# A change to a kernel

A Trainium2 kernel in Tile for eight cores. Each change is traced through the code before it is run; then its result is given, and at the end why.

## The inputs

From the reference program:

~~~python
kernel_name = 'mk_adj_ffn_d1_adj_r2_bdda69'
~~~

The reference program's inputs, by name, type and shape, before any split over the cores:

~~~text
x: bfloat16 [8192, 128]
adj: bfloat16 [8192, 8192]
L0_gnn_gcn_w: bfloat16 [128, 128]
L0_gnn_gcn_b: bfloat16 [128]
L0_gnn_ln_g: bfloat16 [128]
L0_gnn_ln_b: bfloat16 [128]
L0_gnn_w_in: bfloat16 [128, 512]
L0_gnn_conv_w: bfloat16 [256, 4]
L0_gnn_conv_b: bfloat16 [256]
L0_gnn_w_xp: bfloat16 [256, 40]
L0_gnn_w_dt: bfloat16 [8, 256]
L0_gnn_b_dt: bfloat16 [256]
L0_gnn_A_log: bfloat16 [256, 16]
L0_gnn_D_skip: bfloat16 [256]
L0_gnn_w_out: bfloat16 [256, 128]
L0_ffn_W_ih: bfloat16 [512, 128]
L0_ffn_W_hh: bfloat16 [512, 128]
L0_ffn_b_ih: bfloat16 [512]
L0_ffn_b_hh: bfloat16 [512]
L0_ffn_W_lin: bfloat16 [2, 128]
L0_ffn_b_lin: bfloat16 [2]
L0_ffn_fw_att: bfloat16 [1, 128]
L0_ffn_bw_att: bfloat16 [1, 128]
~~~

## The kernel

This version passes the check below. Parts that the changes do not touch are left out, as marked.

~~~python
import numpy as np
import concourse.bass as bass
from concourse import masks, mybir
A = mybir.ActivationFunctionType
O = mybir.AluOpType
BF = mybir.dt.bfloat16
F32 = mybir.dt.float32
U32 = mybir.dt.uint32
G8 = [list(range(8))]
P = 128
NSEG = 4
NITER = 6
ADJ_BUFS = 3
ON_PE = [False] * 10 + [True] * 6
HOLD = {}
GROUPS = ((0, 1), (2,), (3,))
POOL_LAG = 0.0
GATES = (0, 3, 1, 2)
LIMIT = 2.0**-6
EXP_LN = "natural_log_exp_and_others"
def input_shard_spec():
    return {}
class Stage:
    def __init__(self, work, after=(), done=None, lat=0.2, take="", free="", need="", at=0.0):
        self.work, self.after, self.done, self.lat = work, after, done, lat
        self.take, self.free, self.need, self.at = take.split(), free.split(), need.split(), at
class Planner:
    def __init__(self, start):
        self.free_at = {e: start for e in ("PE", "ACT", "DVE", "POOL", "SP", "DMA")}
        self.times = {}
        self.locked = {}
        self.streams = []
    def add(self, gen, prio, chained=True):
        st = next(gen, None)
        if st is not None:
            self.streams.append([gen, prio, 0.0, st, chained])
    def start(self, e):
        gen, prio, at, st, _ = e
        if any(k not in self.times for k in st.after):
            return None
        if any(k in self.locked for k in st.take + st.need):
            return None
        r = max([at, st.at] + [self.times[k] for k in st.after])
        return max(r, self.free_at[st.work[0][0]]), r
    def run(self):
        while self.streams:
            best = None
            for e in self.streams:
                t = self.start(e)
                if t is not None and (best is None or (t[0], e[1]) < best[0]):
                    best = ((t[0], e[1]), e, t[1])
            assert best is not None, [(e[1], e[3].after, e[3].take, e[3].need) for e in self.streams]
            _, e, r = best
            st = e[3]
            for eng, dur in st.work:
                b = max(self.free_at[eng], r)
                r = self.free_at[eng] = b + dur
                r += 0.2
            r += st.lat - 0.2
            if e[4]:
                e[2] = r
            if st.done:
                self.times[st.done] = r
            for k in st.take:
                self.locked[k] = True
            nxt = next(e[0], None)
            for k in st.free:
                self.locked.pop(k)
            if nxt is None:
                self.streams.remove(e)
            else:
                e[3] = nxt
class Kernel:
    def __init__(self, tc, ins, outs):
        self.tc, self.nc, self.ins, self.out = tc, tc.nc, ins, outs[0]
    def load_x(self, wp):
        nc = self.nc
        self.xl = wp.tile([P, 2, 2, 2, P], BF, name="xl")
        xv = self.ins["x"].rearrange("(h p r f) d -> p r h (f d)", h=2, p=P, r=8)
        for h in range(2):
            (nc.sync, nc.scalar)[h].dma_start(
                out=self.xl[:, h].rearrange("p b e d -> p (b e d)"),
                in_=xv[:, bass.ds(self.pid, 1), h].rearrange("p o f -> p (o f)"),
            )
        self.xo = wp.tile([P, NSEG, 2, P], BF, name="xo")
        self.ident = wp.tile([P, P], BF, name="ident")
        masks.make_identity(nc, self.ident[:])
        self.eps = wp.tile([P, 1], F32, name="eps")
        nc.gpsimd.memset(self.eps[:], 1e-5)
        nc.scalar.preload_act_table_set(EXP_LN)
        self.rows_in = wp.tile([16, P], BF, name="rows_in")
        nc.gpsimd.memset(self.rows_in[:], 0.0)
        self.ones_row = wp.tile([1, 512], BF, name="ones_row")
    def fetch(self, q, name, shape, src, dtype=BF):
        t = self.wp.tile(shape, dtype, name=name)
        q.dma_start(out=t[:] if len(src.shape) == len(shape) else t[:].rearrange("p a b -> p (a b)"), in_=src)
        return t
    def load_consts_early(self):
        nc, ins, get = self.nc, self.ins, self.fetch
        g = lambda k: ins["L0_gnn_" + k]
        f = lambda k: ins["L0_ffn_" + k]
        row = lambda ap: ap.unsqueeze(0)
        ac, po = nc.scalar, nc.gpsimd
        R = self.rows_in
        self.gcn_w = get(ac, "gcn_w", [P, P], g("gcn_w")[:, :])
# ... lines 106 to 113 left out
        for m in range(2):
            ac.dma_start(
                out=R[8 + 2 * m : 10 + 2 * m],
                in_=flat[bass.ds(self.pid * 256 + m * 2048, 256)].rearrange("(h l) -> h l", h=2),
            )
        self.w_in = get(po, "w_in", [P, 512], g("w_in")[:, :])
# ... lines 120 to 124 left out
    def load_consts_late(self):
        nc, ins, get = self.nc, self.ins, self.fetch
        g = lambda k: ins["L0_gnn_" + k]
        po = nc.gpsimd
        po.memset(self.ones_row[:], 1.0)
        oh = np.zeros((32, 4, 8, 16), np.float32)
# ... lines 131 to 140 left out
    def load_consts_last(self):
        nc, ins, get = self.nc, self.ins, self.fetch
        f = lambda k: ins["L0_ffn_" + k]
        row = lambda ap: ap.unsqueeze(0)
        po = nc.gpsimd
        xv = ins["x"].rearrange("(s r j p) d -> s p r j d", s=NSEG, r=8, j=2)
        for s in range(NSEG):
            yield Stage([("POOL", 0.7), ("DMA", 0.4)])
            po.dma_start(
                out=self.xo[:, s],
                in_=xv[s][:, bass.ds(self.gpid, 1)].rearrange("p r j d -> p (r j) d"),
            )
        yield Stage([("POOL", 0.7), ("DMA", 0.8)])
        self.wih = get(po, "wih", [P, 4, P], f("W_ih").rearrange("(g p) d -> p g d", p=P))
        yield Stage([("POOL", 0.7), ("DMA", 0.8)])
        self.whh = get(po, "whh", [P, 4, P], f("W_hh").rearrange("(g p) d -> p g d", p=P))
        yield Stage([("POOL", 1.0)])
        self.lb2 = self.wp.tile([2, 512], BF, name="lb2")
        po.dma_start(out=self.lb2[0:1], in_=row(f("b_ih")[:]))
        po.dma_start(out=self.lb2[1:2], in_=row(f("b_hh")[:]))
        yield Stage([("POOL", 1.0)], lat=3.0, done="last")
        self.blin = get(po, "blin", [P, 2], row(f("b_lin")[:]).to_broadcast([P, 2]))
        n = np.arange(32)
        before = (n[None, None, :] < (np.arange(4)[None, :] * 8 + np.arange(8)[:, None])[:, :, None]).astype(np.float32)
        tab = nc.inline_tensor(before.reshape(8, 128), name="before_tab")
        self.before = get(po, "before", [P, 4, 32], tab[bass.ds(self.gpid, 1), :].to_broadcast([P, P]), F32)
    def prep_vectors(self, wp, pp):
        nc = self.nc
        ps = pp.tile([P, 8, P], BF, name="tp")
        nc.tensor.transpose(ps[:, 0, 0:16], self.rows_in[:], self.ident[0:16, 0:16])
        self.vec = wp.tile([P, 16], F32, name="vec")
        nc.scalar.activation(self.vec[:], ps[:, 0, 0:16], A.Copy)
        place = dict(ln_g=(0, 1), ln_b=(1, 1), D=(2, 2), fw=(4, 1), bw=(5, 1), W0=(6, 1), W1=(7, 1), alog=(8, 4))
        self.v = {k: self.vec[:, a : a + w] for k, (a, w) in place.items()}
    def prep_weights(self, wp, pp):
        nc = self.nc
        w_xp = self.w_xp
        self.wk = wp.tile([P, 4, 256], BF, name="wk")
        for h in range(2):
            cs = pp.tile([P, 512], F32, name="rep")
# ... lines 181 to 188 left out
        ps = pp.tile([P, 8, P], BF, name="tp")
        for m in range(2):
            nc.tensor.transpose(ps[0:8, m], w_xp[:, m, 0:8], self.ident[:])
        xpT = wp.tile([8, 2, P], BF, name="xpT")
        nc.vector.tensor_copy(xpT[:], ps[0:8, 0:2])
        self.wc = wp.tile([P, 2, 256], BF, name="wc")
        pw = pp.tile([P, 512], F32, name="misc", bufs=1)
# ... lines 196 to 198 left out
        self.Aneg = wp.tile([P, 4], F32, name="Aneg")
        nc.scalar.activation(self.Aneg[:], self.v["alog"], A.Exp)
        nc.vector.tensor_scalar(self.Aneg[:], self.Aneg[:], -1.0, None, O.mult)
    def prep_lstm(self, wp, pp):
        nc = self.nc
        self.wihT = wp.tile([P, 4, P], BF, name="wihT")
        self.whhT = wp.tile([P, 4, P], BF, name="whhT")
        for key, dst in (("wih", self.wihT), ("whh", self.whhT)):
            yield Stage([("PE", 0.25), ("ACT", 0.5)], after=["last"], need="tp")
            src = getattr(self, key)
            ps = pp.tile([P, 8, P], BF, name="tp")
            for k in range(4):
                nc.tensor.transpose(ps[:, k], src[:, GATES[k]], self.ident[:])
            nc.scalar.activation(dst[:], ps[:, 0:4], A.Copy)
        yield Stage([("POOL", 1.0)])
        e = nc.gpsimd
        self.ones_col = wp.tile([P, 1], BF, name="ones_col")
        e.memset(self.ones_col[:], 1.0)
        self.ones2 = wp.tile([2, 512], BF, name="ones2")
        e.memset(self.ones2[:], 1.0)
        self.thr = wp.tile([P, 1], F32, name="thr")
        e.tensor_sub(self.thr[:], self.blin[:, 0:1], self.blin[:, 1:2])
        self.fmb = wp.tile([P, 1], F32, name="fmb")
        e.tensor_sub(self.fmb[:], self.v["fw"], self.v["bw"])
        nfw = wp.tile([P, 1], F32, name="nfw")
        e.tensor_scalar(nfw[:], self.v["fw"], -1.0, None, O.mult)
        self.diag = {}
        for key, sc in (("2", 2.0), ("nfw", nfw[:]), ("fmb", self.fmb[:])):
            yield Stage([("POOL", 0.65)])
            t = wp.tile([P, P], BF, name="diag" + key)
            e.tensor_scalar(t[:], self.ident[:], sc, None, O.mult)
            self.diag[key] = t
        yield Stage([("POOL", 0.5)])
        self.coef = wp.tile([P, 4, 32], F32, name="coef")
        e.tensor_scalar(self.coef[:], self.before[:], self.fmb[:], self.v["bw"], O.mult, O.add)
        yield Stage([("POOL", 0.9)], done="plstm")
        self.W1c = wp.tile([P, P], BF, name="W1c")
        e.tensor_copy(self.W1c[:], self.v["W1"].to_broadcast([P, P]))
        self.W0c = wp.tile([P, P], BF, name="W0c")
        e.tensor_scalar(self.W0c[:], self.v["W0"].to_broadcast([P, P]), -1.0, None, O.mult)
    def rstd(self, out, var):
        nc = self.nc
        nc.scalar.activation(out, var, A.Ln, bias=self.eps[:])
        nc.scalar.activation(out, out, A.Exp, scale=-0.5)
    def norm_x(self, sp, dst):
# ... lines 244 to 246 left out
        mine = sp.tile([P, 8, P], BF, name="xn_mine", bufs=1)
        mv = sp.tile([P, 8, 2], F32, name="mv", bufs=1)
        rs = sp.tile([P, 8], F32, name="rs8", bufs=1)
        with tc.collective(replica_groups=G8, shared_outs=[dst[:, 0], dst[:, 1]], sems=2) as cc:
            for h in range(2):
                sl = slice(4 * h, 4 * h + 4)
                for i in range(4 * h, 4 * h + 4):
                    st = sp.tile([P, 6], F32, name="st", bufs=4)
# ... lines 255 to 257 left out
            for h in range(2):
                sl = slice(4 * h, 4 * h + 4)
                for i in range(4 * h, 4 * h + 4):
                    (nc.gpsimd if i % 4 == 3 else nc.vector).tensor_scalar(
                        mine[:, i], xl[:, i], mv[:, i, 0:1], rs[:, i : i + 1], O.subtract, O.mult
                    )
                n = cc.remote_dma_broadcast_einops(
                    dv[:, h], mine[:, sl].rearrange("p i d -> p (i d)"), remote_sem=cc.sems[h],
                    repeat="R p f -> S p R f",
                )
            for h in range(2):
                cc.wait_inc(cc.sems[h], n, acquire=[dst[:, h]])
    def load_adj(self, n):
        nc = self.nc
        s, j, h = n // 4, n // 2 % 2, n % 2
        cols = slice(h * 4096, h * 4096 + 4096)
        raw = self.pools["adj"].tile([P, 4096], BF, name="raw")
        if ON_PE[n]:
            av = self.ins["adj"].rearrange("(s r j p) k -> s j r p k", s=NSEG, r=8, j=2)
            nc.sync.dma_start(
                out=raw[:], in_=av[s][j][bass.ds(self.pid, 1), :, cols].rearrange("r p k -> (r p) k")
            )
        else:
            av = self.ins["adj"].rearrange("(s r j g p) k -> s j r p g k", s=NSEG, r=8, j=2, g=4)
            for a in range(4):
                lo = h * 4096 + a * 1024
                nc.sync.dma_start(
                    out=raw[32 * a : 32 * a + 32].rearrange("p (g k) -> p g k", g=4),
                    in_=av[s][j][bass.ds(self.pid, 1), :, :, lo : lo + 1024].rearrange("r p g k -> (r p) g k"),
                )
        self.raws[n] = raw
    def adj_loads(self):
        for n in range(ADJ_BUFS, 16):
            yield Stage(
                [("SP", 0.4 if ON_PE[n] else 1.6), ("DMA", 3.18)],
                after=["flip%d" % (n - ADJ_BUFS)] + ([HOLD[n]] if n in HOLD else []),
                done="raw%d" % n, lat=2.6,
            )
            self.load_adj(n)
    def adj_flips(self):
        nc = self.nc
        unit = 0
        for n in range(16):
            after = ["raw%d" % n] + (["used%d" % (n - 3)] if n >= 3 else [])
            if ON_PE[n]:
                for i in range(4):
# ... lines 304 to 306 left out
                    if i == 0:
                        raw = self.raws.pop(n)
                        aT = self.aTs[n] = self.pools["adjT"].tile([P, 4096], BF, name="aT")
                        rv = raw[:].rearrange("p (k b e) -> p b e k", b=16, e=2)
                    ps = self.pools["psum"].tile([P, 8, P], BF, name="tp")
# ... lines 312 to 325 left out
            else:
                for i in range(2):
                    yield Stage([("DVE", 1.2)], after=after, done="half%d.%d" % (n, i))
                    if i == 0:
                        raw = self.raws.pop(n)
                        aT = self.aTs[n] = self.pools["adjT"].tile([P, 4096], BF, name="aT")
# ... lines 332 to 339 left out
    def adj_products(self):
        nc = self.nc
        for n in range(16):
            blk, h = n // 2, n % 2
            for i in range(4):
# ... lines 345 to 347 left out
                if h + i == 0:
                    agg = self.pools["psum"].tile([P, P], F32, name="agg", bufs=1)
# ... lines 350 to 358 left out
                if last:
                    yield Stage([("ACT", 0.25)], after=["used%d" % n], done="agg%d" % blk)
                    aggT = self.pools["work"].tile([P, P], BF, name="aggT", bufs=4)
                    nc.scalar.activation(aggT[:], agg[:], A.Copy)
                    self.plan.add(self.rows(blk, aggT), -1)
    def rows(self, b, aggT):
# ... lines 365 to 367 left out
        if j == 0:
            self.hT[s] = self.pools["seg"].tile([P, 4 + 256], BF, name="hT")
        hT = self.hT[s]
        yield Stage([("PE", 0.25)], after=["agg%d" % b], take="misc rows%d" % (b % 3))
        hp = pp.tile([P, 512], F32, name="misc", bufs=1)
# ... lines 373 to 375 left out
        hr = sp.tile([P, P], F32, name="hr", bufs=3)
        nc.scalar.activation(hr[:], hp[:, 0:P], A.Relu)
        yield Stage([("DVE", 0.5)])
        st = sp.tile([P, 6], F32, name="st", bufs=4)
        mv = sp.tile([P, 2], F32, name="mv1", bufs=3)
# ... lines 381 to 383 left out
        rs = sp.tile([P, 1], F32, name="rs1", bufs=3)
        self.rstd(rs[:], mv[:, 1:2])
        yield Stage([("DVE", 0.3)])
        hn = sp.tile([P, P], BF, name="hn", bufs=3)
        nc.vector.tensor_scalar(hn[:], hr[:], mv[:, 0:1], rs[:], O.subtract, O.mult)
        yield Stage([("PE", 0.1)], take="tp")
        ps = pp.tile([P, 8, P], BF, name="tp")
# ... lines 391 to 397 left out
    def front(self, s):
# ... lines 399 to 404 left out
        edge = seg.tile([P, 9, 4], BF, name="edge")
        if s == 0:
            nc.vector.memset(edge[:, 0], 0.0)
        else:
            nc.gpsimd.tensor_copy(edge[:, 0], self.last_edge[:, 8])
        with tc.collective(replica_groups=G8, shared_outs=[edge[:, 1:9]], sems=1) as cc:
            (r,) = cc.sems
            n = cc.remote_dma_broadcast_einops(
                edge[:, 1:9], hT[:, 256:260], remote_sem=r, repeat="R p c -> S p R c"
            )
            cc.wait_inc(r, n, acquire=[edge[:, 1:9]])
        yield Stage([("POOL", 0.2)])
        nc.gpsimd.tensor_copy(hT[:, 0:4], edge[:, bass.ds(self.gpid, 1)].rearrange("p o c -> p (o c)"))
        self.last_edge = edge
        yield Stage([("PE", 1.8)])
        sz = seg.tile([P, 2, 256], BF, name="sz")
        u = sp.tile([P, 2, 256], BF, name="u")
        flat = lambda t: t[:].rearrange("p m t -> p (m t)")
        zp = pp.tile([P, 512], F32, name="fr")
# ... lines 424 to 431 left out
        xc = pp.tile([P, 512], F32, name="fr")
# ... lines 433 to 442 left out
        dp = pp.tile([P, 512], F32, name="fr")
# ... lines 444 to 448 left out
        bc = pp.tile([P, 512], F32, name="fr")
# ... lines 450 to 452 left out
        sf = sp.tile([P, 512], F32, name="sf", bufs=1)
# ... lines 454 to 457 left out
        bcs = sp.tile([32, 256], BF, name="bcs")
        nc.scalar.activation(bcs[:], bc[0:32, 0:256], A.Copy)
        yield Stage([("DVE", 1.2)])
        dd = sp.tile([P, 2, 2, 256], BF, name="dd", bufs=1)
        half = lambda t: t[:].rearrange("p (m t) -> p m t", m=2)
        nc.vector.tensor_tensor(dd[:, :, 0], half(sf), half(dp), O.max)
        nc.vector.tensor_mul(dd[:, :, 1], dd[:, :, 0], u[:])
        yield Stage([("POOL", 1.2), ("DMA", 1.1)], lat=2.2, done="sent%d" % s, free="front")
        uds = seg.tile([P, 2, 256], BF, name="uds")
        rx = self.pools["dram"].tile([32, 2, 8, 256], BF, name="rx")
        bca = self.pools["dram"].tile([32, 8, 256], BF, name="bca")
        with tc.collective(replica_groups=G8, shared_outs=[rx[:], bca[:]], sems=1) as cc:
            (sem,) = cc.sems
            n = 0
            for m in range(2):
                n += cc.remote_dma_broadcast_einops(
                    rx[m * 16 : m * 16 + 16], dd[:, m], remote_sem=sem, rearrange="R (S q) v t -> S q v R t"
                )
            n += cc.remote_dma_broadcast_einops(bca[:], bcs[:], remote_sem=sem, repeat="R p t -> S p R t")
            cc.wait_inc(sem, n, acquire=[rx[:], bca[:]])
        self.ready[s] = (rx, bca, sz, uds)
        self.plan.add(self.scan_loads(s), 1, False)
# ... lines 480 to 484 left out
    def scan_loads(self, s):
        nc = self.nc
        rx, bca, _, _ = self.ready[s]
        sp = self.pools["scan"]
        T = 2048
        old = ["scan%d.1" % (4 * s - 5)] if s >= 2 else []
        yield Stage([("SP", 0.4), ("DMA", 0.4)], after=["sent%d" % s] + old, done="dt%d" % s, lat=2.2)
        dt = sp.tile([32, T], BF, name="dt")
        nc.sync.dma_start(out=dt[:], in_=rx[:, 0].rearrange("c r t -> c (r t)"))
        rep = {}
        self.reps[s] = (dt, rep)
        for key, lo in (("B", 0), ("C", 16)):
            yield Stage([("SP", 0.6), ("DMA", 1.6)], after=["sent%d" % s] + old, done="%s%d" % (key, s), lat=2.2)
            rep[key] = sp.tile([P, T], BF, name=key + "rep")
            nc.sync.dma_start(
# ... lines 500 to 502 left out
    def dtu_loads(self):
        for i in range(4 * NSEG):
            s, t = i // 4, i % 4
            after = ["sent%d" % s] + (["scan%d.1" % (i - 3)] if i >= 3 else [])
            yield Stage([("SP", 0.6), ("DMA", 1.6)], after=after, done="dtu%d" % i, lat=2.2)
            dtu = self.pools["scan"].tile([P, 2048], BF, name="dtu", bufs=3)
            self.nc.sync.dma_start(
                out=dtu[:],
                in_=self.ready[s][0][8 * t : 8 * t + 8, 1]
                .rearrange("c r t -> c (r t)").unsqueeze(1).to_broadcast([8, 16, 2048]),
            )
            self.dtus[i] = dtu
    def decays(self):
        nc = self.nc
        for i in range(4 * NSEG):
            s, t = i // 4, i % 4
            for c in range(4):
                after = ["dt%d" % s] + (["scan%d.1" % (i - 2)] if i >= 2 else [])
                n = 4 * i + c
                if n >= 2:
                    after.append("rep%d" % (n - 2))
                yield Stage([("PE", 0.3)], after=after, done="one%d" % n)
                dt = self.reps[s][0]
                if c == 0:
                    dA = self.dAs[i] = self.pools["scan"].tile([P, 2048], F32, name="dA")
                ps = self.pools["psum"].tile([P, 512], F32, name="rep")
# ... lines 529 to 533 left out
    def inputs(self):
        for k in range(8 * NSEG):
            i, c = k // 2, k % 2
            after = ["dtu%d" % i, "B%d" % (i // 4)] + []
            on_pool = k >= 2 and self.plan.free_at["POOL"] < self.plan.free_at["DVE"] + POOL_LAG
            yield Stage([("POOL", 2.15)] if on_pool else [("DVE", 0.61)], after=after, done="mul%d.%d" % (i, c))
            dtu, B = self.dtus[i], self.reps[i // 4][1]["B"]
            sl = slice(c * 1024, c * 1024 + 1024)
            (self.nc.gpsimd if on_pool else self.nc.vector).tensor_mul(dtu[:, sl], dtu[:, sl], B[:, sl])
    def scans(self):
        nc = self.nc
        sp = self.pools["scan"]
        for i in range(4 * NSEG):
            s, t = i // 4, i % 4
            for c in range(2):
                after = ["mul%d.%d" % (i, c), "dA%d.%d" % (i, c), "C%d" % s]
                if s and t >= 2:
                    after.append("sum%d" % (s - 1))
                yield Stage([("DVE", 2.22)], after=after, done="scan%d.%d" % (i, c))
                if c == 0:
                    h = sp.tile([P, 2048], BF, name="h")
                    hc = sp.tile([P, 2048], BF, name="hc", bufs=6)
                    self.chs.setdefault(s, []).append(hc)
                sl = slice(c * 1024, c * 1024 + 1024)
                init = h[:, 1023:1024] if c else (0.0 if s == 0 else self.state[:, t : t + 1])
                nc.vector.tensor_tensor_scan(
                    h[:, sl], self.dAs[i][:, sl], self.dtus[i][:, sl], init, O.mult, O.add
                )
                self.plan.add(self.outputs(i, c, h, hc), 2)
    def outputs(self, i, c, h, hc):
        nc = self.nc
        s, t = i // 4, i % 4
        on_dve = self.plan.free_at["POOL"] > self.plan.free_at["DVE"] + 3.0
        yield Stage(
            [("DVE", 0.62)] if on_dve else [("POOL", 2.15)], after=["scan%d.%d" % (i, c)], done="hc%d.%d" % (i, c)
        )
        sl = slice(c * 1024, c * 1024 + 1024)
        eng = nc.vector if on_dve else nc.gpsimd
        if c == 1 and s < NSEG - 1:
            eng.tensor_copy(self.state[:, t : t + 1], h[:, 2047:2048])
        eng.tensor_mul(hc[:, sl], h[:, sl], self.reps[s][1]["C"][:, sl])
        if t == 3 and c == 1:
            self.plan.add(self.back(s), 1)
    def tp_tile(self, s):
        pp = self.pools["psum"]
        return pp.tile([P, 8, P], BF, name="misc", bufs=1) if s == NSEG - 1 else pp.tile([P, 8, P], BF, name="tp")
    def rstd_dve(self, out, var):
        v = self.nc.vector
        sp = self.pools["work"]
        I32 = mybir.dt.int32
        vh = sp.tile([P, 2], F32, name="vh", bufs=1)
        t = sp.tile([P, 2], F32, name="nt", bufs=1)
# ... lines 586 to 589 left out
        for _ in range(2):
# ... lines 591 to 593 left out
    def back(self, s):
        nc, tc = self.nc, self.tc
        sp, pp, seg = self.pools["work"], self.pools["psum"], self.pools["seg"]
        _, _, sz, uds = self.ready[s]
        ch = self.chs.pop(s)
        hcs = ["hc%d.%d" % (4 * s + t, c) for t in range(4) for c in range(2)]
        yield Stage([("PE", 1.9)], after=hcs + ["uds%d" % s], take="misc")
        yp = pp.tile([P, 512], F32, name="misc", bufs=1)
        for b in range(16):
            for t in range(4):
                nc.tensor.matmul(
                    yp[:, b * 32 : b * 32 + 32], ch[t][:, b * P : b * P + P], self.ohT[:, t], start=t == 0, stop=t == 3
                )
        yield Stage([("ACT", 0.6)], done="sum%d" % s, free="misc")
        ys = sp.tile([P, 8, 2, 32], BF, name="ys", bufs=1)
        nc.scalar.activation(ys[:].rearrange("p r j c -> p (r j c)"), yp[:], A.Copy)
        yield Stage([("POOL", 1.0), ("DMA", 0.4)], lat=2.2, done="y%d" % s)
        yT = sp.tile([P, 8, 2, 32], BF, name="yT", bufs=1)
        with tc.collective(replica_groups=G8, shared_outs=[yT[:]], sems=1) as cc:
            (sem,) = cc.sems
            n = cc.remote_dma_broadcast_einops(
                yT[:].rearrange("p r j c -> p r (j c)"),
                ys[:].rearrange("p r j c -> p r (j c)"),
                remote_sem=sem,
                rearrange="R p S f -> S p R f",
            )
            cc.wait_inc(sem, n, acquire=[yT[:]])
        yield Stage([("POOL", 1.2)])
        tmp = sp.tile([P, 2, 2, P], BF, name="tmp", bufs=1)
        for m in range(2):
            for j in range(2):
                nc.gpsimd.tensor_copy(
                    tmp[:, m, j].rearrange("p (r q) -> p r q", r=8), yT[:, :, j, m * 16 : m * 16 + 16]
                )
# ... lines 628 to 633 left out
        y2 = sp.tile([P, 2, 256], BF, name="y2")
# ... lines 635 to 638 left out
        both = sp.tile([P, 2, 2, P], BF, name="both")
        x2 = pp.tile([P, 512], F32, name="misc", bufs=1)
        mv = sp.tile([P, 2, 2], F32, name="mv2")
        rs = sp.tile([P, 2], F32, name="rs2")
        for j in range(2):
# ... lines 644 to 647 left out
            st = sp.tile([P, 6], F32, name="st", bufs=4)
# ... lines 649 to 653 left out
        else:
            self.rstd(rs[:], mv[:, :, 1])
        nc.scalar.activation(both[:, 0], x2[:, 0:256].rearrange("p (j d) -> p j d", j=2), A.Copy)
        yield Stage([("DVE", 0.6)], free="misc")
        for j in range(2):
# ... lines 659 to 669 left out
    def tail_storage(self):
        yield Stage([("POOL", 1.0)], after=["flip15", "agg7"], done="arena")
        nc = self.nc
        adj, adjT = self.pools["adj"], self.pools["adjT"]
        arenas = [adj.tile([P, 4096], BF, name="raw") for _ in range(3)]
        arenas += [adjT.tile([P, 4096], BF, name="aT") for _ in range(2)]
        used = [0] * 5
        def take(k, n, dt=BF):
            w = 2 if dt is F32 else 1
            ap = arenas[k][:, used[k] : used[k] + n * w]
            used[k] += n * w
            assert used[k] <= 4096
            return ap.bitcast(F32) if dt is F32 else ap
        v = self.t = {}
        v["io"] = take(0, 2048).rearrange("p (s g t) -> p s g t", s=4, g=2)
        v["sf"] = take(0, 1024, F32).rearrange("p (s t) -> p s t", s=4)
        v["tg"] = take(1, 1024).rearrange("p (s t) -> p s t", s=4)
        v["th"] = take(1, 1024).rearrange("p (s t) -> p s t", s=4)
        v["H"] = take(1, 2048).rearrange("p (k s t) -> p k s t", k=2, s=4)
        v["w"] = take(2, 1024).rearrange("p (s t) -> p s t", s=4)
        v["inc"] = take(2, 1024).rearrange("p (s t) -> p s t", s=4)
        v["c"] = take(4, 1028, F32).rearrange("p (s t) -> p s t", s=4)
        v["D"] = take(3, 2056).rearrange("p (k s t) -> p k s t", k=2, s=4)
        v["E"] = [take(3, 66, F32).rearrange("p (r v) -> p r v", v=2) for _ in range(NITER - 1)]
        v["tot"] = take(3, 4, F32)
        v["tots"] = take(3, 32, F32)
        v["m8"] = take(3, 128, F32)
        v["err"] = take(3, 5, F32)
        v["errs"] = take(3, 40, F32)
        v["bad"] = take(3, 1, F32)
        v["gap"] = take(3, 8, F32).rearrange("p (s v) -> p s v", v=2)
        v["off"] = take(3, 4, F32)
        v["cb"] = take(2, 512).rearrange("p (s t) -> p s t", s=4)
        v["one"] = take(2, 256)
        v["res"] = take(4, 1024).rearrange("p (s j d) -> p s j d", s=4, j=2)
        nc.gpsimd.memset(v["D"][:, 1, :, 0:1], 0.0)
        nc.gpsimd.memset(v["one"], 1.0)
        for E in v["E"]:
            nc.gpsimd.memset(E[:, 0:1], 0.0)
        self.G = {}
    def gate_banks(self, s):
        pp = self.pools["psum"]
        tags = (("fr", "fr"), ("rep", "rep"), ("tp", "tp"), ("agg", "misc"))[s]
        one = dict(agg=1, misc=1)
        self.G[s] = [pp.tile([P, 2, 256], F32, name=t, **({"bufs": 1} if t in one else {})) for t in tags]
        return self.G[s]
    def lstm(self, s):
        nc = self.nc
        free = (["sent3"], ["dA15.1"], ["xT2"], ["sum3"])[s]
        for it in range(NITER):
            yield Stage(
                [("PE", 1.7 if it == 0 else 0.85)], need="tp" if it == 0 else "",
                after=["arena", "plstm", "xT%d" % s, "dA15.1", "xT2"] + free
                + (["e%d.%d" % (s, it - 2)] if it >= 2 else []),
            )
            t = self.t
            k = it % 2
            if it == 0:
                G = self.gate_banks(s)
            for g in (3, 2, 0, 1):
                o = G[g // 2][:, g % 2]
                if it == 0:
# ... lines 732 to 764 left out
    def exchange(self, group):
        nc, tc = self.nc, self.tc
        lo, n = group[0], len(group)
        sl = slice(lo, lo + n)
        for it in range(NITER - 1):
            yield Stage([("POOL", 1.2)], after=["y3"] + ["H%d.%d" % (s, it) for s in group], done="x%d.%d" % (lo, it), lat=0.7)
            for s in group:
                self.plan.times["x%d.%d" % (s, it)] = self.plan.times["x%d.%d" % (lo, it)]
            t = self.t
            E = t["E"]
            h = t["D"][:, 1, sl, 256:257] if it == 0 else t["H"][:, it % 2, sl, 255:256]
            nc.gpsimd.tensor_copy(t["c"][:, sl, 256:257], h)
            dst = E[it][:, 1 + 8 * lo : 1 + 8 * lo + 8 * n].rearrange("p (s r) v -> p s r v", s=n)
            with tc.collective(replica_groups=G8, shared_outs=[dst], sems=1) as cc:
                (sem,) = cc.sems
                m = cc.remote_dma_broadcast_einops(
                    dst, t["c"][:, sl, 255:257], remote_sem=sem, repeat="R p s v -> S p s R v"
                )
                cc.wait_inc(sem, m, acquire=[dst])
            if it > NITER - 3:
                continue
            yield Stage(
                [("POOL", 0.2)], after=["x%d.%d" % (q, it) for q in range(max(lo - 1, 0), lo + 1)],
                done="e%d.%d" % (lo, it),
            )
            for s in group:
                self.plan.times["e%d.%d" % (s, it)] = self.plan.times["e%d.%d" % (lo, it)]
            before = lambda e: e[:, bass.DynSlice(self.gpid + 8 * lo, n, step=8), 1:2]
            out = t["D"][:, it % 2, sl, 0:1]
            if it:
                nc.gpsimd.tensor_sub(out, before(E[it]), before(E[it - 1]))
            else:
                nc.gpsimd.tensor_copy(out, before(E[it]))
    def attention(self, s):
        nc = self.nc
        t = self.t
        G = self.G[s]
        H = t["H"][:, (NITER - 1) % 2, s]
# ... lines 803 to 805 left out
        nc.tensor.matmul(lg, self.W0c[:], H, start=False, stop=True)
        yield Stage([("DVE", 0.45)], done="tot%d" % s)
        nc.vector.scalar_tensor_tensor(
            t["w"][:, s], lg, self.thr[:], H, O.is_gt, O.mult, accum_out=t["tot"][:, s : s + 1]
        )
        yield Stage([("DVE", 0.65)])
        nc.vector.tensor_tensor_scan(t["inc"][:, s], t["one"], t["w"][:, s], 0.0, O.mult, O.add)
        yield Stage([("PE", 0.7)], done="po%d" % s)
        po = G[1]
# ... lines 815 to 827 left out
    def verdict(self):
        nc, tc = self.nc, self.tc
        last = NITER - 1
        biggest = lambda out, x: nc.vector.tensor_reduce(
            out=out, in_=x, axis=mybir.AxisListType.X, op=O.max, apply_absolute_value=True
        )
        for s in range(4):
            yield Stage([("DVE", 0.35)], after=["H%d.%d" % (s, last)] + ["tot%d" % k for k in range(4)])
            t = self.t
            biggest(t["err"][:, s : s + 1], t["D"][:, 1 - last % 2, s, 1:257])
        yield Stage([("POOL", 0.4)])
        own = lambda it, v: t["E"][it][:, bass.DynSlice(self.gpid + 1, 4, step=8), v : v + 1]
        nc.gpsimd.tensor_sub(t["gap"][:, :, 0:1], t["c"][:, :, 255:256], own(last - 1, 0))
        nc.gpsimd.tensor_sub(t["gap"][:, :, 1:2], t["H"][:, last % 2, :, 255:256], own(last - 2, 1))
        yield Stage([("DVE", 0.1)])
        biggest(t["err"][:, 4:5], t["gap"].rearrange("p s v -> p (s v)"))
        yield Stage([("POOL", 0.8)], lat=3.0)
        errs = t["errs"].rearrange("p (r e) -> p r e", r=8)
        with tc.collective(replica_groups=G8, shared_outs=[errs], sems=1) as cc:
            (sem,) = cc.sems
            m = cc.remote_dma_broadcast_einops(errs, t["err"], remote_sem=sem, repeat="R p e -> S p R e")
            cc.wait_inc(sem, m, acquire=[errs])
        yield Stage([("DVE", 0.3), ("PE", 0.1), ("DVE", 0.1)])
        nc.vector.reduce_max(t["bad"], t["errs"], axis=mybir.AxisListType.X)
        bad = self.wp.tile([P, 1], BF, name="bad")
        nc.vector.tensor_scalar(bad[:], t["bad"], LIMIT, None, O.is_gt)
        ps = self.G[0][0][:, 0]
        nc.tensor.matmul(ps[0:1, 0:1], bad[:], self.ones_col[:], start=True, stop=True)
        self.flag = self.wp.tile([1, 1], mybir.dt.int32, name="flag")
        nc.vector.tensor_copy(self.flag[:], ps[0:1, 0:1])
    def finish(self):
        nc, tc = self.nc, self.tc
        yield Stage([("POOL", 0.9)], after=["tot%d" % s for s in range(4)], lat=1.8)
        t = self.t
        tv = t["tots"]
        dst = tv.rearrange("p (s r) -> p s r", r=8)
        with tc.collective(replica_groups=G8, shared_outs=[dst], sems=1) as cc:
            (sem,) = cc.sems
            m = cc.remote_dma_broadcast_einops(dst, t["tot"], remote_sem=sem, repeat="R p s -> S p s R")
            cc.wait_inc(sem, m, acquire=[dst])
        q = [self.pools["scan"].tile([P, 2048], BF, name="hc", bufs=6) for _ in range(4)]
        yield Stage([("DVE", 1.0)])
        m8 = t["m8"].rearrange("p (s r) -> p s r", s=4)
        nc.vector.tensor_mul(m8, tv.unsqueeze(1).to_broadcast([P, 4, 32]), self.coef[:])
        nc.vector.reduce_sum(t["off"], m8, axis=mybir.AxisListType.X)
        nc.vector.tensor_copy(t["cb"], t["off"].unsqueeze(2).to_broadcast([P, 4, P]))
        for s in range(4):
            yield Stage([("PE", 0.15)], after=["po%d" % s])
            po = self.G[s][1]
            for j in range(2):
                nc.tensor.matmul(
                    po[:, j, 0:P], t["cb"][:, s], self.ident[:], start=False, stop=True, skip_group_check=True
                )
            yield Stage([("DVE" if s % 2 else "ACT", 0.35)], done="res%d" % s)
            if s % 2:
                nc.vector.tensor_copy(t["res"][:, s], po[:, :, 0:P])
            else:
                nc.scalar.activation(t["res"][:, s], po[:, :, 0:P], A.Copy)
        yield Stage([("POOL", 1.0), ("DMA", 6)])
        fin = [x[:].rearrange("p (r f) -> p r f", r=8) for x in q]
        with tc.collective(replica_groups=G8, shared_outs=fin, sems=4) as cc:
            for s in range(4):
                m = cc.remote_dma_broadcast_einops(
                    fin[s], t["res"][:, s].rearrange("p j d -> p (j d)"), remote_sem=cc.sems[s], repeat="R p f -> S p R f"
                )
            for s in range(4):
                cc.wait_inc(cc.sems[s], m, acquire=[fin[s]])
        for s in range(4):
            yield Stage([("SP", 0.5), ("DMA", 1.6)])
            nc.sync.dma_start(
                out=self.out[s * 2048 : s * 2048 + 2048].rearrange("(r p j) d -> p r (j d)", r=8, j=2), in_=fin[s]
            )
    def sequential(self):
        nc, tc = self.nc, self.tc
        N, U = 8192, 16
        with tc.sbuf_pool(name="seq", bufs=1) as qp, tc.sbuf_pool(name="step", bufs=2) as sp:
            H = qp.tile([P, N], BF, name="Hs")
            w = qp.tile([P, N], BF, name="ws")
            inc = qp.tile([P, N], BF, name="incs")
            x2 = qp.tile([P, N], BF, name="x2s")
            c = qp.tile([P, 1], F32, name="cs")
            h = qp.tile([P, 1], BF, name="hs")
            nc.vector.memset(c[:], 0.0)
            nc.vector.memset(h[:], 0.0)
            for s in range(NSEG):
                dst = x2[:, s * 2048 : s * 2048 + 2048].rearrange("p (r t) -> p r t", r=8)
                with tc.collective(replica_groups=G8, shared_outs=[dst], sems=1) as cc:
                    (sem,) = cc.sems
                    n = cc.remote_dma_broadcast_einops(dst, self.xT[:, s, 0], remote_sem=sem, repeat="R p t -> S p R t")
                    cc.wait_inc(sem, n, acquire=[dst])
            xn = qp.tile([P, N], BF, name="xns")
            mean = qp.tile([P, P], BF, name="means")
            nc.vector.memset(mean[:], 1.0 / P)
            with tc.psum_pool(name="lnp", bufs=2) as pp:
                for b in range(N // 512):
                    sl = slice(b * 512, b * 512 + 512)
                    mu = pp.tile([P, 512], F32, name="mu")
                    nc.tensor.matmul(mu[:], mean[:], x2[:, sl], start=True, stop=True)
                    d = sp.tile([P, 512], F32, name="ds")
                    nc.vector.tensor_sub(d[:], x2[:, sl], mu[:])
                    sq = sp.tile([P, 512], BF, name="sqs")
                    nc.vector.tensor_mul(sq[:], d[:], d[:])
                    var = pp.tile([P, 512], F32, name="var")
                    nc.tensor.matmul(var[:], mean[:], sq[:], start=True, stop=True)
                    rs = sp.tile([P, 512], F32, name="rss")
                    self.rstd(rs[:], var[:])
                    nc.vector.tensor_mul(xn[:, sl], d[:], rs[:])
            with tc.psum_pool(name="seqp", bufs=2) as pp:
                with tc.For_i(0, N // U, 1) as i:
                    xc = sp.tile([P, U], BF, name="xc")
                    nc.vector.tensor_copy(xc[:], xn[:, bass.ds(i * U, U)])
                    g = pp.tile([P, U, 4], F32, name="g")
# ... lines 940 to 946 left out
                    hc = sp.tile([P, U], BF, name="hcs")
                    for u in range(U):
                        prev = hc[:, u - 1 : u] if u else h[:]
                        for k in range(4):
                            nc.tensor.matmul(
                                g[:, u, k : k + 1], self.whhT[:, k], prev, start=False, stop=True, skip_group_check=True
                            )
                        a = sp.tile([P, 4], F32, name="a")
# ... lines 955 to 958 left out
                        th = sp.tile([P, 1], F32, name="ths")
                        nc.scalar.activation(th[:], c[:], A.Tanh)
                        nc.vector.tensor_mul(hc[:, u : u + 1], th[:], a[:, 1:2])
                    nc.vector.tensor_copy(h[:], hc[:, U - 1 : U])
                    nc.vector.tensor_copy(H[:, bass.ds(i * U, U)], hc[:])
                tot = qp.tile([P, 32], F32, name="tots")
                one = qp.tile([P, 256], BF, name="ones")
                nc.vector.memset(one[:], 1.0)
                for b in range(32):
                    sl = slice(b * 256, b * 256 + 256)
                    ps = pp.tile([P, 256], F32, name="lg")
                    nc.tensor.matmul(ps[:], self.W1c[:], H[:, sl], start=True, stop=False)
                    nc.tensor.matmul(ps[:], self.W0c[:], H[:, sl], start=False, stop=True)
                    nc.vector.scalar_tensor_tensor(
                        w[:, sl], ps[:], self.thr[:], H[:, sl], O.is_gt, O.mult, accum_out=tot[:, b : b + 1]
                    )
                    nc.vector.tensor_tensor_scan(inc[:, sl], one[:], w[:, sl], 0.0, O.mult, O.add)
                off = qp.tile([P, 32], F32, name="offs")
                al = qp.tile([P, 1], F32, name="als")
                nc.vector.tensor_tensor_scan(off[:], one[:, 0:32], tot[:], 0.0, O.mult, O.add)
                nc.vector.tensor_mul(al[:], off[:, 31:32], self.v["bw"])
                nc.vector.tensor_sub(off[:], off[:], tot[:])
                nc.vector.tensor_scalar(off[:], off[:], self.fmb[:], al[:], O.mult, O.add)
                for b in range(64):
                    sl = slice(b * P, b * P + P)
                    cb = sp.tile([P, P], BF, name="cbs")
                    nc.vector.tensor_copy(cb[:], off[:, b // 2 : b // 2 + 1].to_broadcast([P, P]))
                    po = pp.tile([P, P], F32, name="pos")
# ... lines 987 to 992 left out
                    res = sp.tile([P, P], BF, name="ress")
                    nc.vector.tensor_copy(res[:], po[:])
                    nc.sync.dma_start(out=self.out[sl, :], in_=res[:])
    def prep(self, wp, pp):
        yield Stage([("PE", 0.1), ("ACT", 0.1)], at=19.0)
        self.prep_vectors(wp, pp)
        yield Stage([("PE", 1.0), ("DVE", 2.2), ("ACT", 0.1)], at=20.0, need="tp misc")
        self.prep_weights(wp, pp)
    def pipeline(self, wp, pp):
        plan = self.plan = Planner(18.0)
        plan.free_at["DMA"] = 27.6
        plan.free_at["POOL"] = 21.0
        plan.times["xn0"], plan.times["xn1"] = 25.5, 30.0
        for n in range(ADJ_BUFS):
            plan.times["raw%d" % n] = (18.0, 21.0, 26.0)[n]
        self.load_consts_late()
        plan.add(self.prep(wp, pp), 2)
        plan.add(self.adj_loads(), 6, False)
        plan.add(self.adj_flips(), 1.5, False)
        plan.add(self.adj_products(), 1.5, False)
        plan.add(self.decays(), 1, False)
        plan.add(self.inputs(), 0, False)
        plan.add(self.dtu_loads(), 1, False)
        plan.add(self.scans(), 2, False)
        plan.add(self.load_consts_last(), 9)
        plan.add(self.prep_lstm(wp, pp), 9)
        plan.add(self.tail_storage(), 3)
        for n in range(NSEG):
            plan.add(self.lstm(n), 3 - (n == 3))
        for group in GROUPS:
            plan.add(self.exchange(group), 2)
        plan.add(self.verdict(), 5)
        plan.add(self.finish(), 3)
        plan.run()
    def run(self):
        nc, tc = self.nc, self.tc
        self.pid = nc.partition_id()
        self.vpid = self.gpid = self.pid
        self.aTs = {}
        self.raws, self.hT, self.ready, self.reps, self.dtus, self.dAs, self.chs = {}, {}, {}, {}, {}, {}, {}
        with tc.sbuf_pool(name="w", bufs=1) as wp:
            self.xT = wp.tile([P, NSEG, 2, 256], BF, name="xT")
            self.state = wp.tile([P, 4], F32, name="state")
            with (
                tc.sbuf_pool(name="xn", bufs=1) as xp,
                tc.sbuf_pool(name="adj", bufs=ADJ_BUFS) as ap,
                tc.sbuf_pool(name="adjT", bufs=3) as atp,
                tc.sbuf_pool(name="work", bufs=2) as sp,
                tc.sbuf_pool(name="seg", bufs=4) as seg,
                tc.sbuf_pool(name="scan", bufs=2) as scp,
                tc.tile_pool(name="dram", bufs=2, space=bass.MemoryType.DRAM) as dp,
                tc.psum_pool(name="ps", bufs=2) as pp,
                tc.manual_schedule(),
            ):
                self.pools = dict(adj=ap, adjT=atp, work=sp, seg=seg, scan=scp, dram=dp, psum=pp)
                self.xn = xp.tile([P, 2, 16, 2, P], BF, name="xn")
                self.wp = wp
                self.load_x(wp)
                self.load_consts_early()
                for n in range(ADJ_BUFS):
                    self.load_adj(n)
                self.norm_x(sp, self.xn)
                self.pipeline(wp, pp)
            again = nc.values_load(self.flag[0:1, 0:1], min_val=0, max_val=P)
            with tc.If(again > 0):
                self.sequential()
def kernel(tc, ins, outs):
    Kernel(tc, ins, outs).run()
~~~

## The check

Each version is built for the chip and then run in the instruction-level simulator with its race detector on. The run must end, and the outputs must be finite and agree with the reference within bounds. A version can fail by a data race, a semaphore race, a deadlock, NaN or inf, wrong values, a read of memory that it has not written, or a refusal by the build. The simulator fills memory that was never written with NaN and refuses most reads of bytes that still belong to an earlier tile. Tile gives a tile its slot at its first write; tiles of one tag take their slots in the order in which the code first writes them, while other ready work may be reordered; a deadlock over slots is found when the kernel is built.

## Change 1, to the kernel above

~~~diff
--- before.py
+++ after.py
@@ -1,6 +1,7 @@
 import numpy as np
 import concourse.bass as bass
 from concourse import masks, mybir
+from concourse.libnrt import PhysicalAddress, get_dma_mask_from_physical, logical_to_physical_core_id
 A = mybir.ActivationFunctionType
 O = mybir.AluOpType
 BF = mybir.dt.bfloat16
@@ -701,7 +702,6 @@
         v["off"] = take(3, 4, F32)
         v["cb"] = take(2, 512).rearrange("p (s t) -> p s t", s=4)
         v["one"] = take(2, 256)
-        v["res"] = take(4, 1024).rearrange("p (s j d) -> p s j d", s=4, j=2)
         nc.gpsimd.memset(v["D"][:, 1, :, 0:1], 0.0)
         nc.gpsimd.memset(v["one"], 1.0)
         for E in v["E"]:
@@ -871,6 +871,7 @@
         nc.vector.tensor_mul(m8, tv.unsqueeze(1).to_broadcast([P, 4, 32]), self.coef[:])
         nc.vector.reduce_sum(t["off"], m8, axis=mybir.AxisListType.X)
         nc.vector.tensor_copy(t["cb"], t["off"].unsqueeze(2).to_broadcast([P, 4, P]))
+        fin = [x[:].rearrange("p (r f) -> p r f", r=8) for x in q]
         for s in range(4):
             yield Stage([("PE", 0.15)], after=["po%d" % s])
             po = self.G[s][1]
@@ -880,18 +881,29 @@
                 )
             yield Stage([("DVE" if s % 2 else "ACT", 0.35)], done="res%d" % s)
             if s % 2:
-                nc.vector.tensor_copy(t["res"][:, s], po[:, :, 0:P])
+                nc.vector.tensor_copy(fin[s][:, 0].rearrange("p (j d) -> p j d", j=2), po[:, :, 0:P])
             else:
-                nc.scalar.activation(t["res"][:, s], po[:, :, 0:P], A.Copy)
+                nc.scalar.activation(fin[s][:, 0].rearrange("p (j d) -> p j d", j=2), po[:, :, 0:P], A.Copy)
         yield Stage([("POOL", 1.0), ("DMA", 6)])
-        fin = [x[:].rearrange("p (r f) -> p r f", r=8) for x in q]
-        with tc.collective(replica_groups=G8, shared_outs=fin, sems=4) as cc:
-            for s in range(4):
-                m = cc.remote_dma_broadcast_einops(
-                    fin[s], t["res"][:, s].rearrange("p j d -> p (j d)"), remote_sem=cc.sems[s], repeat="R p f -> S p R f"
-                )
-            for s in range(4):
-                cc.wait_inc(cc.sems[s], m, acquire=[fin[s]])
+        with tc.collective(replica_groups=G8, shared_outs=fin, sems=5) as cc:
+            came, passed = cc.sems[:4], cc.sems[4]
+            done = cc.remote_sem_update_broadcast(passed).ins
+            for arm in tc.SwitchCoreId([mybir.EngineType.Pool]):
+                rank = arm.logical % 8
+                home = arm.logical - rank
+                phys = [logical_to_physical_core_id(home + r, arm.node_id_4, trn_type="TRN2") for r in range(8)]
+                reach = [get_dma_mask_from_physical(phys[r], phys[0]) for r in range(8)]
+                if rank:
+                    to = PhysicalAddress.from_phys(phys[0], node_id=arm.node_id_4)
+                    for s in range(4):
+                        cc.remote_dma(
+                            fin[s][:, rank], fin[s][:, 0], remote_sem=came[s],
+                            pid=to.pnc, routing_id=to.rid, dma_engine_mask=reach[rank],
+                        )
+                else:
+                    for s in range(4):
+                        cc.wait_inc(came[s], sum(m.bit_count() for m in reach[1:]), acquire=[fin[s]])
+            cc.wait_inc(passed, done.remote_sem_inc(), acquire=fin)
         for s in range(4):
             yield Stage([("SP", 0.5), ("DMA", 1.6)])
             nc.sync.dma_start(
~~~

### Trace

1. The hunks, in diff order.
 - Import: `PhysicalAddress`, `get_dma_mask_from_physical` and `logical_to_physical_core_id`, all host-side helpers.
 - `tail_storage`: the `v["res"]` view of arena 4 (1024 bf16 elements) is removed.
 - `finish`, top: `fin` is now built before the loop over segments. It views the four `hc` tiles in `q` as [128, 8, 256].
 - `finish`, loop: results of segment s go into `fin[s][:, 0]` instead of `t["res"][:, s]`.
 - `finish`, collective: four broadcasts and four waits become five semaphores, a broadcast semaphore update on `passed`, a Pool switch over core ids, four sends on ranks 1 to 7, four waits on rank 0, and a wait on `passed` everywhere.

2. The removed view. `t["res"]` was named only in `finish`: two writes and one send, all replaced. Arena 4 now holds only `c`, 1028 F32 = 2056 of 4096 elements, so its assert holds. No printed line reads `res` by the old key.

3. Slots of `q`. Tag `hc` has `bufs=6`. `scans` makes one tile per i, 16 in all, numbered 0 to 15; `q` adds 16 to 19. In rotation these take the slots of tiles 10, 11, 12 and 13. Tiles 10 and 11 belong to segment 2, tiles 12 and 13 to segment 3. Can the earlier first write deadlock or overtake a reader? The readers are the `ch[t]` matmuls of `back(2)` and `back(3)`. `finish` starts after `tot0` to `tot3`, which follow the LSTM of segment 3, whose stage needs `xT3` and `sum3`. Those matmuls were therefore emitted earlier, and Tile makes the new first write wait for their release. This closes without a cycle.

4. The new copies. `po[:, :, 0:P]` is [128, 2, 128] in PSUM, read by ACT for s = 0 and 2 and by DVE for s = 1 and 3. The destination `fin[s][:, 0]` has 256 contiguous bf16 elements, viewed as (2, 128). Shapes match, each instruction has one PSUM input, and the bf16 output is in SBUF. The narrow-write hazard in the Trainium skill's PSUM page concerns output in PSUM, so it does not apply. Each tile's first write is now this copy, and it covers elements 0 to 255 of 2048 only.

5. Rank 0's data. At rank r, `fin[s][:, rank], fin[s][:, 0]` sends the local block 0 to block r on core 0. For r = 1, block 1 (elements 256 to 511); for r = 4, block 4 (1024 to 1279); for r = 7, block 7 (1792 to 2047). Core 0's own result is already in block 0. All eight blocks are filled with no overlap. Could a remote write meet core 0's local write? Its local copy touches block 0 only and the remote ones touch 1 to 7; the old tile's bytes are covered by `shared_outs=fin`, as in the other collectives.

6. Rank 0's waits. For each s the seven senders use `remote_sem=came[s]` and masks `reach[1]` to `reach[7]`. The wait amount is `sum(m.bit_count() for m in reach[1:])`, the same seven masks towards the same `phys[0]`, one count per selected engine. Four separate semaphores keep the four segments apart, which agrees with the Trainium skill's DMA page: a semaphore shared by transfers in flight would let one fill another's count. How the helper scales the count is not printed; the masks at least agree on both sides. No printed line makes this wait unreachable.

7. The `passed` semaphore. `cc.remote_sem_update_broadcast(passed)` is issued before the switch, so it does not follow the arrivals at core 0. Does any core depend on it for data? Core 0 executes its four `came` waits first, then `passed`; its acquisition is thus backed by arrivals. A rank from 1 to 7 waits only for `passed`, whose increments every core emits before any `wait_inc` in that block. No cycle follows, since no sender waits on core 0's data. On ranks 1 to 7 this wait proves only that peers issued the update; it carries no payload into `fin`.

8. The stores that follow. The loop after the collective is unchanged and stands outside the switch:
 `nc.sync.dma_start(out=self.out[s * 2048 : s * 2048 + 2048]..., in_=fin[s])`.
 Every rank runs it. Each one reads [128, 8, 256], all 2048 elements of each partition. Who writes those bytes on each rank?
 - Rank 0: block 0 locally, blocks 1 to 7 from the seven peers. Complete.
 - Rank 1: block 0 locally. The only `remote_dma` has `pid=to.pnc` with `to` made from `phys[0]`, so nothing is addressed to core 1. Blocks 1 to 7 have no writer.
 - Rank 4 and rank 7: the same.
 Before the change each rank's broadcast had `repeat="R p f -> S p R f"`, delivering block r to every core; that delivery is gone and its reader remains.

9. What lies in those blocks. On ranks 1 to 7, elements 256 to 2047 of `fin[0]` sit in a slot last filled by an earlier `hc` tile, by `eng.tensor_mul(hc[:, sl], ...)` on both halves. They are therefore bytes belonging to an earlier tile of the tag, not fresh data. The new tile's writes reach only 256 of 2048 elements, 12.5 percent. The `acquire=fin` on `passed` orders the store but writes nothing. By the stated check, most reads of bytes that still belong to an earlier tile are refused. If the read were let through, seven cores would store scan products into their outputs, finite but wrong for 7 of 8 blocks; whether the comparison looks at those cores is not printed.

10. Remaining places. The send source `fin[s][:, 0]` is read by both the remote DMA and the SP store on ranks 1 to 7: two reads, no conflict. The switch contains no `yield`, so planning is not split. `sequential` uses none of the altered names. Left-out lines of `lstm` and `attention` do not write `q`, which is created in `finish`.

11. Weighing. The gather itself looks sound on core 0. The fault that is met on every schedule is the unconditional store on ranks 1 to 7, which reads seven blocks of each `fin` tile that nothing writes under that tile, over bytes left by older `hc` tiles. It is met at the SP store, before any output comparison, so a stale read ranks above wrong values. The uncertainty is whether the acquisition of shared outputs counts as their delivery and only core 0's output is compared, in which case the version would pass. The forecast is a read of another tile's data.

Verdict before the run: it reads memory that it has not written, or goes out of bounds (chance of passing: 27 in 100).

### Result

The version read memory that it had not written, or went out of bounds.

~~~text
concourse.bass_interp.WorkerFailure: Worker process crashed during simulation: 2 (exit code 1), 3 (exit code 1), 4 (exit code 1), 5 (exit code 1), 6 (exit code 1), 7 (exit code 1), 8 (exit code 1)
Worker 2 raised RuntimeError: Attempt to read data for sbuf tensor hc_2850 (id: 291) accessed memory that's potentially conflicting with
- hc_2060 (line 556, id: 253)
(The other workers' errors are in this exception's `raised`, and on stderr.)
~~~

## Trying a fix

Steps 8 and 9 found it: worker 2's hc_2850 is a `fin` tile, hc_2060 an older `hc` tile from `scans`; workers 2 to 8 failed, the seven non-gathering ranks. The store must run only where the gather completes, so it moves under a rank test.

~~~diff
--- before.py
+++ after.py
@@ -905,9 +905,12 @@
                         cc.wait_inc(came[s], sum(m.bit_count() for m in reach[1:]), acquire=[fin[s]])
             cc.wait_inc(passed, done.remote_sem_inc(), acquire=fin)
-        for s in range(4):
-            yield Stage([("SP", 0.5), ("DMA", 1.6)])
-            nc.sync.dma_start(
-                out=self.out[s * 2048 : s * 2048 + 2048].rearrange("(r p j) d -> p r (j d)", r=8, j=2), in_=fin[s]
-            )
+        yield Stage([("POOL", 2.8), ("DMA", 6.4)])
+        for arm in tc.SwitchCoreId([mybir.EngineType.Pool]):
+            if arm.logical % 8 == 0:
+                for s in range(4):
+                    nc.gpsimd.dma_start(
+                        out=self.out[s * 2048 : s * 2048 + 2048].rearrange("(r p j) d -> p r (j d)", r=8, j=2),
+                        in_=fin[s],
+                    )
     def sequential(self):
         nc, tc = self.nc, self.tc
~~~

Rank 0 alone stores, and there all eight blocks have writers and the acquired counts order the read. The other ranks read only block 0, which they wrote. The stores go to the Pool queue because the switch runs on Pool. The risk is that the comparison also looks at ranks 1 to 7, whose outputs now stay unwritten; a lesser one is the second switch. The deliberate gather onto core 0 makes a pass slightly likelier than not. Chance of passing: 56 in 100.

The patched version passed the check.

The pass confirms that the read of the older tile is gone. Unless `sequential` ran, which is not printed, it also shows that the comparison asked for no stored result from ranks 1 to 7. Nothing was run on a chip. The patch cures that read but gives up those ranks' result stores and moves rank 0's off SP. "must run only where the gather completes" is too strong: filling the seven blocks elsewhere would also serve. Workers 2 to 8 as "the seven non-gathering ranks" is likely, not printed. "Rank 0 alone stores" omits `sequential`, whose stores stay on every rank.

## Why change 1 failed

The deciding rule comes from the check: bytes of a slot that the new tile has not written still belong to the earlier tile, and most reads of them, this store's included, are refused. `acquire=fin` on `passed` only makes later accesses wait for a count; it writes nothing.

Before the change, `repeat="R p f -> S p R f"` filled all eight blocks on every core.

On a chip (not run), the failing version's ranks 1 to 7 would store leftovers.

The trace in hindsight. Step 8 decided it, with step 9 naming the bytes.

Step 7 is false in "Core 0 executes its four `came` waits first, then `passed`": `wait_inc` executes nothing by default; it declares counts, and later accesses to the acquired buffers wait. Its "A rank from 1 to 7 waits only for `passed`" is false too: an access to `fin` after the switch waits for the largest count that any arm announced on `came`, and the join pads the other arms up to it.

Step 9 is false in "wrong for 7 of 8 blocks": on ranks 1 to 7 block 0 holds the rank's own rows but is stored as rank 0's, so 8 of 8 are wrong.

Step 3's ordering leans on partly left-out `lstm` and `attention`.

Step 11's doubt is settled: acquisition is not delivery. In the patched version ranks 1 to 7 no longer store from `fin`, so unless `sequential` runs their outputs stay unwritten, and the check still passed.

To carry over. When a broadcast becomes a gather to one core, check on each other core who now writes every byte that a later read still takes, be it a store or any other use; an `acquire=` on a bare semaphore supplies order, not data.
